# A change to a kernel

A Trainium2 kernel in Tile. Each change is traced through the code before it is run; then its result is given, and at the end why.

## The kernel

This version passes the check below. Parts that the changes do not touch are left out, as marked.

~~~python
from contextlib import ExitStack
import concourse.bass as bass
import concourse.tile as tile
from concourse import mybir
from concourse.masks import make_identity
from concourse._compat import with_exitstack
FP = mybir.dt.float32
AF = mybir.ActivationFunctionType
ALU = mybir.AluOpType
AX = mybir.AxisListType
PSUM = bass.MemoryType.PSUM
DRAM = bass.MemoryType.DRAM
P = 128
BK = 512
HEAD = 8
GRP = 4
SLOT = 32
KS = 16
I32 = mybir.dt.int32
U32 = mybir.dt.uint32
FR = mybir.dt.float32r
MAX_LOGIT = 75
HI = -4096
def _cuts(n, w):
    return [(s, min(w, n - s)) for s in range(0, n, w)]
@with_exitstack
# ... lines 27 to 48 left out
):
    nc = tc.nc
    N, C = x.shape
    assert C == P
    HD = wq.shape[0]
    assert HD == C * HEAD
    KC = HD // P
    NG = C // GRP
    rows = _cuts(N, P)
    NT = len(rows)
    NF = N // P
    REM = N - NF * P
    cols = _cuts(N, BK)
    NC = len(cols)
    assert NC <= 6
    EPS = 1e-5
    const = ctx.enter_context(tc.tile_pool(name="const", bufs=1))
    keep = ctx.enter_context(tc.tile_pool(name="keep", bufs=1))
    dram = ctx.enter_context(tc.tile_pool(name="dram", bufs=1, space=DRAM))
    ident = const.tile([P, P], FP, name="ident")
    make_identity(nc, ident)
    ones = const.tile([P, P], FP, name="ones")
    nc.gpsimd.memset(ones, 1.0)
    eps = const.tile([P, 1], FP, name="eps")
    nc.gpsimd.memset(eps, EPS)
    x_sb = keep.tile([P, NT, C], FP, name="x_sb")
    deg = keep.tile([P, NT], FP, name="deg")
    nc.gpsimd.memset(deg, 1.0)
    adjT = dram.tile([N, N], FP, name="adjT")
    nbr = keep.tile([P, NT, KS], I32, name="nbr")
    nval = keep.tile([P, NT, KS], FP, name="nval")
    nc.gpsimd.memset(nval, 0.0)
    amin = keep.tile([P, NT], FP, name="amin")
    nc.gpsimd.memset(amin, 0.0)
    ovf = keep.tile([1, 1], I32, name="ovf")
    few = keep.tile([P, 1], FP, name="few")
    def neighbours(t, sz, a):
        nc.vector.tensor_reduce(amin[:sz, t : t + 1], a[:sz], axis=AX.X, op=ALU.min)
        yield
        for i in range(0, KS, 8):
            v = nval[:sz, t, i : i + 8]
            nc.vector.max(v, a[:sz])
            yield
            nc.vector.max_index(nbr[:sz, t, i : i + 8].bitcast(U32), v, a[:sz])
            yield
            if i + 8 < KS:
                nc.vector.match_replace(a[:sz], v, a[:sz], 0.0)
                yield
    def load_rows(eng, dst, src):
        if NF:
            eng.dma_start(dst[:, :NF], src[: NF * P].rearrange("(t p) c -> p t c", p=P))
        if REM:
            eng.dma_start(dst[:REM, NF], src[NF * P :])
    def store_rows(eng, dst, src):
        if NF:
            eng.dma_start(dst[: NF * P].rearrange("(t p) c -> p t c", p=P), src[:, :NF])
        if REM:
            eng.dma_start(dst[NF * P :], src[:REM, NF])
    load_rows(nc.sync, x_sb, x)
    def row_of(pool, src, name):
        r = pool.tile([1, src.shape[0]], FP, name=name)
        nc.sync.dma_start(r, src.rearrange("(o c) -> o c", o=1))
        return r
    def column_of(pool, src, name):
        r = pool.tile([src.shape[0], 1], FP, name=name)
        nc.sync.dma_start(r, src.rearrange("(c o) -> c o", o=1))
        return r
    def transposed(pool, work, ps, src, name):
        r, c = src.shape
        nr, ncc = r // P, c // P
        nat = work.tile([P, nr, c], FP, name=f"{name}_nat", tag="w_nat")
        nc.sync.dma_start(nat, src.rearrange("(t p) c -> p t c", p=P))
        dst = pool.tile([P, ncc, r], FP, name=name)
        for j in range(ncc):
            for i0, iw in _cuts(nr, 4):
                pt = ps.tile([P, BK], FP, name="w_ps", tag="tr")
# ... lines 125 to 130 left out
    def norm_relu(pool, ps, name):
        h = pool.tile([P, NT, C], FP, name=f"h_{name}")
        hT = pool.tile([C, N], FP, name=f"hT_{name}")
        mv = pool.tile([P, NT, 2], FP, name=f"mv_{name}")
        nc.gpsimd.memset(mv, 1.0)
        for t, (_, sz) in enumerate(rows):
            st = pool.tile([P, nc.vector.BN_STATS_DIM], FP, name="ln_st", tag="ln_st", bufs=3)
            nc.vector.bn_stats(st[:sz], x_sb[:sz, t])
            nc.vector.bn_aggr(mv[:sz, t], st[:sz])
        rstd = pool.tile([P, NT], FP, name=f"rstd_{name}")
        nc.scalar.activation(rstd, mv[:, :, 1], AF.Sqrt, bias=eps)
        nc.vector.reciprocal(rstd, rstd)
        for t, (_, sz) in enumerate(rows):
# ... lines 144 to 148 left out
        for t0, tw in _cuts(NT, 4):
            pt = ps.tile([P, BK], FP, name="ln_ps", tag="tr")
# ... lines 151 to 159 left out
    with ExitStack() as ph:
        lp = ph.enter_context(tc.tile_pool(name="l0", bufs=1))
        ap = ph.enter_context(tc.tile_pool(name="l0_adj", bufs=3))
        tp = ph.enter_context(tc.tile_pool(name="l0_adjT", bufs=3))
        ps = ph.enter_context(tc.tile_pool(name="l0_ps", bufs=4, space=PSUM))
        pm = ph.enter_context(tc.tile_pool(name="l0_pm", bufs=2, space=PSUM))
        w0_sb = lp.tile([C, C], FP, name="w0_sb")
        nc.sync.dma_start(w0_sb, w0)
        b0_sb = row_of(lp, b0, "b0_sb")
        for t, (r0, sz) in enumerate(rows):
            a = ap.tile([P, N], FP, name="a_nat")
            nc.sync.dma_start(a[:sz], adj[r0 : r0 + sz])
            nc.vector.reduce_sum(deg[:sz, t : t + 1], a[:sz], axis=AX.X)
            at = tp.tile([P, NT, P], FP, name="a_tr")
            for m0, mw in _cuts(NT, 4):
                pt = ps.tile([P, 4, P], FP, name="a_ps", tag="tr")
# ... lines 176 to 188 left out
        dinv = lp.tile([P, NT], FP, name="dinv")
# ... lines 190 to 192 left out
        fc = lp.tile([P, NT, C], FP, name="fc")
        for t, (r0, sz) in enumerate(rows):
            pf = pm.tile([P, C], FP, name="fc_ps", tag="mm")
# ... lines 196 to 198 left out
        for t, (r0, sz) in enumerate(rows):
            at = tp.tile([P, NT, P], FP, name="a_tr")
            load_rows(nc.sync, at[:, :, :sz], adjT[:, r0 : r0 + sz])
            po = pm.tile([P, C], FP, name="l0_o", tag="mm")
# ... lines 203 to 209 left out
    VW = HEAD + 1
    QKV = 3 * HEAD + 1
    q_at, k_at, v_at = (slice(i * HEAD, (i + 1) * HEAD) for i in range(3))
    qkv_c = dram.tile([P, N + 1, QKV], FP, name="qkv_c")
    o_c = dram.tile([P, N, HEAD], FP, name="o_c")
    KW = NF * P + P
    q_n = dram.tile([N, C, HEAD], FP, name="q_n")
    kv_n = dram.tile([N, C, 2 * HEAD], FP, name="kv_n")
    more_n = dram.tile([N, C, VW], FP, name="more_n")
    o_g = dram.tile([NG, P, GRP * NT * VW], FP, name="o_g")
    def runs(d, t0, n=P):
        sh, r = d * N % P, d * N // P + t0
        if sh + n <= P:
            return [(0, n, sh, r)]
        return [(0, P - sh, sh, r), (P - sh, n, 0, r + 1)]
    def from_heads(eng, dst, src, d, t0, nt, n=P):
        for p0, p1, c, r in runs(d, t0, n):
            eng.dma_start(dst[p0:p1], src[c : c + p1 - p0, r : r + nt])
    def to_heads(eng, dst, src, d, t0, nt, n=P):
        for p0, p1, c, r in runs(d, t0, n):
            eng.dma_start(dst[c : c + p1 - p0, r : r + nt], src[p0:p1])
    top = keep.tile([P, 4], FP, name="top")
    x1_d = dram.tile([N, C], FP, name="x1_d")
    store_rows(nc.sync, x1_d, x_sb)
    with ExitStack() as ph:
        lp = ph.enter_context(tc.tile_pool(name="l1p", bufs=1))
        wk_pool = ph.enter_context(tc.tile_pool(name="l1w", bufs=2))
        op = ph.enter_context(tc.tile_pool(name="l1o", bufs=2))
        ps = ph.enter_context(tc.tile_pool(name="l1p_ps", bufs=2, space=PSUM))
        pm = ph.enter_context(tc.tile_pool(name="l1p_pm", bufs=6, space=PSUM))
        def by_head(src, name, bound=None):
            nat = wk_pool.tile([P, KC, C], FP, name=f"{name}_nat", tag="w_nat")
            nc.sync.dma_start(nat, src.rearrange("(t p) c -> p t c", p=P))
            if bound is not None:
                sq = wk_pool.tile([P, KC, C], FP, name="sq")
                n2 = wk_pool.tile([P, KC], FP, name="n2")
# ... lines 246 to 248 left out
            dst = lp.tile([P, HEAD, C], FP, name=name)
            for i0, iw in _cuts(KC, 4):
                pt = ps.tile([P, BK], FP, name="w_ps", tag="tr")
# ... lines 252 to 263 left out
        _, hT = norm_relu(lp, ps, "1")
        zero = lp.tile([P, QKV], FP, name="zero")
        nc.gpsimd.memset(zero, 0.0)
        nc.sync.dma_start(qkv_c[:, N], zero)
        for c0, cw in cols:
            ot = op.tile([P, BK, QKV], FP, name="qkv")
            nc.gpsimd.memset(ot[:, :, 3 * HEAD :], 1.0)
            for i in range(3):
                for e in range(HEAD):
                    pq = pm.tile([P, BK], FP, name="qkv_ps", tag="mm")
# ... lines 274 to 283 left out
    def load_wo(lp, wk_pool, ps, tag):
        wo_nat = wk_pool.tile([P, HD], FP, name="wo_nat", tag=tag)
        nc.sync.dma_start(wo_nat, wo)
        wo_h = wo_nat.rearrange("p (c k) -> p k c", k=HEAD)
        woT = lp.tile([P, HEAD, C], FP, name="woT")
        for k0, kw in _cuts(HEAD, 4):
            pt = ps.tile([P, 4, C], FP, name="wo_ps", tag="tr")
            for k in range(kw):
                nc.tensor.transpose(pt[:, k], wo_h[:, k0 + k], ident)
            nc.vector.tensor_copy(woT[:, k0 : k0 + kw], pt[:, :kw])
        return woT
    def project_out(op, ps, woT, t):
        r0, sz = rows[t]
        o = op.tile([P, P, HEAD], FP, name="o_cr", tag="tmp")
# ... lines 298 to 301 left out
        po = ps.tile([P, C], FP, name="l1_o", tag="tr")
# ... lines 303 to 308 left out
    NB = -(-N // BK)
    BW = -(-N // NB // 2) * 2
    blocks = [min(b * BW, N - BW) for b in range(NB)]
    assert N % 2 == 0
    CH = 3
    with ExitStack() as ph:
        lp = ph.enter_context(tc.tile_pool(name="l1_c", bufs=1))
        knp = ph.enter_context(tc.tile_pool(name="l1_kn", bufs=1))
        kp = ph.enter_context(tc.tile_pool(name="l1_k", bufs=2))
        lg = ph.enter_context(tc.tile_pool(name="l1_lg", bufs=4))
        big = ph.enter_context(tc.tile_pool(name="l1_big", bufs=3))
        tm = ph.enter_context(tc.tile_pool(name="l1_tm", bufs=2))
        sm = ph.enter_context(tc.tile_pool(name="l1_sm", bufs=2))
        ps_l = ph.enter_context(tc.tile_pool(name="l1_psl", bufs=2, space=PSUM))
        ps_o = ph.enter_context(tc.tile_pool(name="l1_pso", bufs=1, space=PSUM))
        ps_t = ph.enter_context(tc.tile_pool(name="l1_pst", bufs=1, space=PSUM))
        LAG = 6
        cw = lp.tile([P, NT, KS], FP, name="c_w")
        HT = 12
        def split(raw, his, los):
            four = knp.tile([P, HT, GRP, 4, HEAD], FP, name="four")[:, : raw.shape[2]]
            f = [four[:, :, :, e].rearrange("p t i k -> p i t k") for e in range(4)]
            for e in his:
                nc.vector.tensor_scalar(
                    f[e].bitcast(I32), raw.bitcast(I32), HI, None, ALU.bitwise_and
                )
            for e in los:
                nc.gpsimd.tensor_tensor(f[e], raw, f[his[0]], ALU.subtract)
            return four
        def prepare(g, got):
            raw = kp.tile([P, GRP, NT, QKV], FP, name="raw")
            rest = kp.tile([P, GRP, SLOT], FP, name="v_rest")
# ... lines 341 to 354 left out
            kT = kp.tile([P, KW], FR, name="kT")
            qT = kp.tile([P, N], FR, name="qT")
            got.append((kT, qT, raw, rest))
            nc.gpsimd.memset(kT[:, NF * P :].bitcast(FP), 0.0)
            for at, his, los, dst in ((k_at, (0, 1), (2, 3), kT), (q_at, (0, 2), (1, 3), qT)):
                for m0, mw in _cuts(NT, 4):
# ... lines 361 to 364 left out
                    pt = ps_t.tile([P, BK], FP, name="f_ps", tag="tr")
# ... lines 366 to 382 left out
        def sums(g, oT):
            ro = lp.tile([P, NT, GRP, VW], FP, name="o_raw")
            for m0, mw in _cuts(NT, 4):
                pt = ps_t.tile([P, 4, GRP, SLOT], FP, name="o_ps", tag="tr")
# ... lines 387 to 402 left out
        def by_node(g):
            raw = big.tile([P, GRP, NT, QKV], FP, name="n_raw", tag="big")
            for i in range(GRP):
                from_heads(nc.sync, raw[:, i], qkv_c, g * GRP + i, 0, NT)
            yield "loaded"
            kv = lp.tile([P, NT, GRP, 2, HEAD], FP, name="n_kv", tag="n_kv")
            qn = lp.tile([P, NT, GRP, HEAD], FP, name="n_q")
            for dst, src in (
                (kv[:, :, :, 0], k_at),
                (kv[:, :, :, 1], v_at),
                (qn, q_at),
            ):
                nc.gpsimd.tensor_copy(dst, raw[:, :, :, src].rearrange("p i t k -> p t i k"))
                yield
            yield
            hs = slice(g * GRP, (g + 1) * GRP)
            store_rows(
                nc.sync,
                kv_n[:, hs].rearrange("n i k -> n (i k)"),
                kv.rearrange("p t i e k -> p t (i e k)"),
            )
            store_rows(
                nc.sync, q_n[:, hs].rearrange("n i k -> n (i k)"), qn.rearrange("p t i k -> p t (i k)")
            )
            yield
        def search(t):
            r0, sz = rows[t]
            a = big.tile([P, N], FP, name="an", tag="big")
            nc.sync.dma_start(a[:sz], adj[r0 : r0 + sz])
            yield "loaded"
            yield from neighbours(t, sz, a)
        def ahead(gens):
            gens = list(gens)
            next(gens[0])
            yield
            for a, b in zip(gens, gens[1:] + [None]):
                for n, _ in enumerate(a):
                    yield
                    if n == 0 and b is not None:
                        next(b)
                        yield
        S = 2
        def from_neighbours():
            nc.scalar.activation(cw, nval, AF.Exp, scale=2.0)
# ... lines 447 to 449 left out
            todo = [(t, s0) for t in range(NT) for s0 in range(0, KS, S)]
            qs, kvs, cs, accs = {}, {}, {}, {}
            def load(b):
                t, s0 = todo[b]
                r0, sz = rows[t]
                if s0 == 0:
                    qs[t] = tm.tile([P, C, HEAD], FP, name="c_q", tag="c_q")
                    nc.sync.dma_start(qs[t][:sz], q_n[r0 : r0 + sz])
                kvs[b] = big.tile([P, S, C, 2, HEAD], FP, name="c_kv", tag="big")
                for e in range(S):
                    nc.gpsimd.indirect_dma_start(
                        out=kvs[b][:sz, e].rearrange("p c e k -> p (c e k)"),
                        out_offset=None,
                        in_=kv_n.rearrange("n c k -> n (c k)"),
                        in_offset=bass.IndirectOffsetOnAxis(
                            ap=nbr[:sz, t, s0 + e : s0 + e + 1], axis=0
                        ),
                    )
            def logits(b):
                t, s0 = todo[b]
                sz = rows[t][1]
                cs[b] = sm.tile([P, S, C], FP, name="c_c")
                for e in range(S):
                    z = tm.tile([P, C, HEAD], FP, name="c_z", tag="tmp")
                    nc.vector.tensor_tensor(
                        z[:sz], kvs[b][:sz, e, :, 0], qs[t][:sz], ALU.mult
                    )
                    yield
                    nc.vector.reduce_sum(cs[b][:sz, e], z[:sz], axis=AX.X)
                    yield
            def values(b):
                t, s0 = todo[b]
                r0, sz = rows[t]
                c, kv = cs.pop(b), kvs.pop(b)
                if s0 == 0:
                    accs[t] = lp.tile([P, C, VW], FP, name="c_acc", tag="n_kv")
                    nc.gpsimd.memset(accs[t], 0.0)
                acc = accs[t]
                nc.vector.tensor_tensor(
                    c[:sz], c[:sz], cw[:sz, t, s0 : s0 + S, None].to_broadcast([sz, S, C]), ALU.mult
                )
                for e in range(S):
                    z = tm.tile([P, C, HEAD], FP, name="c_z", tag="tmp")
                    nc.vector.tensor_tensor(
                        z[:sz],
                        kv[:sz, e, :, 1],
                        c[:sz, e, :, None].to_broadcast([sz, C, HEAD]),
                        ALU.mult,
                    )
                    yield
                    nc.vector.tensor_tensor(
                        acc[:sz, :, :HEAD], acc[:sz, :, :HEAD], z[:sz], ALU.add
                    )
                    nc.vector.tensor_tensor(
                        acc[:sz, :, HEAD], acc[:sz, :, HEAD], c[:sz, e], ALU.add
                    )
                    yield
                if s0 + S == KS:
                    nc.sync.dma_start(more_n[r0 : r0 + sz], acc[:sz])
            load(0)
            yield
            for b in range(len(todo) + 1):
# ... lines 512 to 516 left out
                if b:
                    yield from values(b - 1)
                if b < len(todo):
                    sz = rows[todo[b][0]][1]
                    nc.scalar.activation(cs[b][:sz], cs[b][:sz], AF.Exp, scale=2.0)
        def normalise(g):
            w = GRP * VW
            ro = tm.tile([P, NT, GRP, VW], FP, name="r_raw", tag="tmp")
            co = tm.tile([P, NT, GRP, VW], FP, name="r_more", tag="c_q")
            flat = ro.rearrange("p t i k -> p (t i k)")
            nc.sync.dma_start(flat[:, : NF * w], o_g[g, :, : NF * w])
            if REM:
                nc.sync.dma_start(flat[:REM, NF * w :], o_g[g, :REM, NF * w :])
            hs = slice(g * GRP, (g + 1) * GRP)
            load_rows(
                nc.sync,
                co.rearrange("p t i k -> p t (i k)"),
                more_n[:, hs].rearrange("n i k -> n (i k)"),
            )
            yield
            yield
            yield
            rs = sm.tile([P, NT, GRP], FP, name="r_rs")
            on = lp.tile([P, GRP, NT, HEAD], FP, name="r_on")
            for t0, nt, sz in ((0, NF, P), (NF, 1, REM)):
                if not (nt and sz):
                    continue
                ts = slice(t0, t0 + nt)
                nc.vector.tensor_tensor(ro[:sz, ts], ro[:sz, ts], co[:sz, ts], ALU.add)
                nc.vector.reciprocal(rs[:sz, ts], ro[:sz, ts, :, HEAD])
                nc.vector.tensor_tensor(
                    on[:sz, :, ts].rearrange("p i t k -> p t i k"),
                    ro[:sz, ts, :, :HEAD],
                    rs[:sz, ts, :, None].to_broadcast([sz, nt, GRP, HEAD]),
                    ALU.mult,
                )
                for i in range(GRP):
                    to_heads(nc.sync, o_c, on[:sz, i, ts], g * GRP + i, t0, nt, sz)
                yield
        woT = load_wo(lp, big, ps_t, "big")
        def by_turns(a, b):
            gens = [a, b]
            while gens:
                for gen in list(gens):
                    try:
                        next(gen)
                        yield
                    except StopIteration:
                        gens.remove(gen)
        first = by_turns(
            ahead(search(t) for t in range(NT)), ahead(by_node(g) for g in range(NG))
        )
        beside = [(from_neighbours(), -1)]
        done = 0
        for t, (r0, sz) in enumerate(rows):
# ... lines 572 to 576 left out
        def step(gens, summed):
            while gens and gens[0][1] < summed:
                try:
                    next(gens[0][0])
                    return True
                except StopIteration:
                    gens.pop(0)
        def run(gen):
            for _ in gen:
                pass
        items = [(t, i) for t in range(NF) for i in range(GRP)] + ([(NF, 0)] if REM else [])
        last_t = items[-1][0]
        waiting = []
        def times_values(at_least):
            while len(waiting) > at_least:
# ... lines 592 to 595 left out
                if t == 0:
                    accs.append(ps_o.tile([P, BK], FP, name="acc"))
# ... lines 598 to 611 left out
                if t == last_t:
                    if b == 0:
                        oTs.append(kp.tile([P, N], FP, name="oT", bufs=1))
# ... lines 615 to 619 left out
        got, oTs, accs = [], [], []
        soon = []
        with tc.manual_schedule():
# ... lines 623 to 626 left out
            for n, (o, k) in enumerate(_cuts(len(stream), CH)):
                s = ps_l.tile([P, CH, BK], FP, name="sT")
                p = lg.tile([P, CH, BW], FP, name="p")
# ... lines 630 to 668 left out
    with ExitStack() as ph:
        gp = ph.enter_context(tc.tile_pool(name="l1g", bufs=1))
        gw = ph.enter_context(tc.tile_pool(name="l1g_w", bufs=2))
        g_l = ph.enter_context(tc.tile_pool(name="l1g_l", bufs=1, space=PSUM))
        g_t = ph.enter_context(tc.tile_pool(name="l1g_t", bufs=1, space=PSUM))
        g_o = ph.enter_context(tc.tile_pool(name="l1g_o", bufs=1, space=PSUM))
        q_f = dram.tile([N, P, HEAD], FP, name="q_f")
        k_f = dram.tile([N, P, HEAD], FP, name="k_f")
        v_f = dram.tile([N, P, VW], FP, name="v_f")
        o_f = dram.tile([N, P, HEAD], FP, name="o_f")
        nc.vector.tensor_reduce(
            top[:, 2:3], nval.rearrange("p t k -> p (t k)"), axis=AX.X, op=ALU.max
# ... lines 681 to 683 left out
        more_than = gp.tile([P, 1], FP, name="more_than")
        nc.vector.tensor_reduce(more_than, nval[:, :, KS - 1], axis=AX.X, op=ALU.max)
        nc.vector.tensor_tensor(top[:, 3:4], top[:, 3:4], more_than, ALU.max)
        pt = g_t.tile([P, BK], FP, name="g_tr", tag="tr")
        nc.tensor.transpose(pt[:4, :P], top, ident)
        t4 = gp.tile([4, 1], FP, name="top4")
        nc.vector.tensor_reduce(t4, pt[:4, :P], axis=AX.X, op=ALU.max)
        pt = g_t.tile([P, BK], FP, name="g_tr", tag="tr")
        nc.tensor.transpose(pt[:1, :4], t4, ident[:4, :4])
        bnd = gp.tile([1, 6], FP, name="bound")
# ... lines 694 to 704 left out
        pt = g_t.tile([P, BK], FP, name="g_tr", tag="tr")
# ... lines 706 to 708 left out
        flag = gp.tile([1, 2], I32, name="flag")
# ... lines 710 to 715 left out
        with tc.For_i(0, once):
            for r0, sz in rows:
                for at, dst in ((0, q_f), (HEAD, k_f), (2 * HEAD, v_f)):
                    b = gw.tile([P, P, dst.shape[2]], FP, name="bounce", tag="b")
# ... lines 720 to 723 left out
        def flat(src):
            return src.rearrange("r c h -> (r c) h")
        with tc.For_i(0, heads) as d:
            nat = []
            for src in (q_f, k_f, v_f):
                a = gp.tile([P, NT, src.shape[2]], FP, name=f"g_nat{len(nat)}")
# ... lines 730 to 733 left out
            kT = gp.tile([HEAD, N], FP, name="g_kT")
            for t, (r0, sz) in enumerate(rows):
                pt = g_t.tile([P, BK], FP, name="g_tr", tag="tr")
                nc.tensor.transpose(pt[:HEAD, :sz], k[:sz, t], ident[:sz, :sz])
                nc.vector.tensor_copy(kT[:, r0 : r0 + sz], pt[:HEAD, :sz])
            o = gp.tile([P, NT, HEAD], FP, name="g_o")
            for t, (r0, sz) in enumerate(rows):
                an = gw.tile([P, N], FP, name="g_adj")
                nc.sync.dma_start(an[:sz], adj[r0 : r0 + sz])
                pt = g_t.tile([P, BK], FP, name="g_tr", tag="tr")
                nc.tensor.transpose(pt[:HEAD, :sz], q[:sz, t], ident[:sz, :sz])
                qT = gw.tile([HEAD, P], FP, name="g_qT")
                nc.vector.tensor_copy(qT[:, :sz], pt[:HEAD, :sz])
                pl = g_l.tile([P, NC, BK], FP, name="g_l")
# ... lines 748 to 754 left out
                mx = gw.tile([P, 1], FP, name="g_mx")
# ... lines 756 to 758 left out
                po = g_o.tile([P, VW], FP, name="g_acc")
                for m, (m0, mz) in enumerate(rows):
                    pt = g_t.tile([P, BK], FP, name="g_tr", tag="tr")
# ... lines 762 to 764 left out
                    pT = gw.tile([P, P], FP, name="g_pT")
# ... lines 766 to 769 left out
                rs = gw.tile([P, 1], FP, name="g_rs")
# ... lines 771 to 773 left out
        with tc.For_i(0, once):
            for r0, sz in rows:
                b = gw.tile([P, P, HEAD], FP, name="bounce", tag="b")
# ... lines 777 to 783 left out
    with ExitStack() as ph:
        lp = ph.enter_context(tc.tile_pool(name="l2", bufs=1))
        wk_pool = ph.enter_context(tc.tile_pool(name="l2w", bufs=2))
        ap = ph.enter_context(tc.tile_pool(name="l2_adj", bufs=4))
        ps = ph.enter_context(tc.tile_pool(name="l2_ps", bufs=2, space=PSUM))
# ... lines 789 to 796 left out
        di = lp.tile([P, NT], FP, name="di")
# ... lines 798 to 800 left out
        diB = lp.tile([P, N], FP, name="diB")
        for t, (r0, sz) in enumerate(rows):
            dg = lp.tile([P, P], FP, name="dg", tag="dg", bufs=2)
            nc.vector.tensor_scalar_mul(dg[:sz, :sz], ident[:sz, :sz], di[:sz, t : t + 1])
            pd = ps.tile([P, BK], FP, name="d_ps", tag="tr")
            nc.tensor.matmul(pd[:, :sz], ones[:sz], dg[:sz, :sz], start=True, stop=True)
            nc.scalar.copy(diB[:, r0 : r0 + sz], pd[:, :sz])
        ag = lp.tile([C, N], FP, name="ag")
        with tc.tile_pool(name="l2_pa", bufs=1, space=PSUM) as pa:
            pg = pa.tile([C, NC, BK], FP, name="pg")
            for t, (r0, sz) in enumerate(rows):
                a = ap.tile([P, N], FP, name="a2")
# ... lines 813 to 822 left out
        y = lp.tile([C, N], FP, name="y2")
        st = lp.tile([C, NC, nc.vector.BN_STATS_DIM], FP, name="bn_st")
        for c, (c0, cw) in enumerate(cols):
            py = ps.tile([P, BK], FP, name="y_ps", tag="tr")
# ... lines 827 to 834 left out
        mv = lp.tile([C, 2], FP, name="bn_mv")
        nc.vector.bn_aggr(mv, st.rearrange("p c k -> p (c k)"))
        rstd = lp.tile([C, 1], FP, name="bn_rstd")
        nc.scalar.activation(rstd, mv[:, 1:2], AF.Sqrt, bias=eps)
        nc.vector.reciprocal(rstd, rstd)
        for c, (c0, cw) in enumerate(cols):
# ... lines 841 to 843 left out
            for t, (r0, sz) in enumerate(rows):
                if c0 <= r0 < c0 + cw:
                    pt = ps.tile([P, BK], FP, name="y_tr", tag="tr")
                    nc.tensor.transpose(pt[:sz, :C], y[:, r0 : r0 + sz], ident)
                    nc.vector.tensor_tensor(x_sb[:sz, t], x_sb[:sz, t], pt[:sz, :C], ALU.add)
    gate_d = dram.tile([N + 1, 2 * C], FP, name="gate_d")
    with ExitStack() as ph:
        lp = ph.enter_context(tc.tile_pool(name="l3", bufs=1))
        w3_sb = lp.tile([C, C], FP, name="w3_sb")
# ... lines 853 to 855 left out
        bn = lp.tile([P, NT, C], FP, name="bn")
        more = lp.tile([P, NT, C], FP, name="more")
        nc.gpsimd.memset(more, 0.0)
        with tc.tile_pool(name="l3w", bufs=1) as wk_pool, tc.tile_pool(
            name="l3_pw", bufs=4, space=PSUM
        ) as ps, tc.tile_pool(name="l3_tab", bufs=4) as tp:
            w1T = transposed(lp, wk_pool, ps, w1, "w1T")
            h, hT = norm_relu(lp, ps, "3")
            for t, (r0, sz) in enumerate(rows):
                pw = ps.tile([P, BK], FP, name="ab_ps", tag="tr")
# ... lines 866 to 875 left out
                g = tp.tile([P, 2, C], FP, name="tab")
# ... lines 877 to 880 left out
            z = tp.tile([1, 2 * C], FP, name="tab_z")
            nc.vector.memset(z, 0.0)
            nc.sync.dma_start(gate_d[N : N + 1], z)
        def gated(pool, t, sz, idx, val, k):
            g = pool.tile([P, k, 2 * C], FP, name="g")
            for i in range(k):
                nc.gpsimd.indirect_dma_start(
                    out=g[:sz, i],
                    out_offset=None,
                    in_=gate_d,
                    in_offset=bass.IndirectOffsetOnAxis(ap=idx[:sz, i : i + 1], axis=0),
                )
            z = pool.tile([P, k, C], FP, name="z")
            nc.vector.tensor_tensor(
                z[:sz], g[:sz, :, :C], bn[:sz, t][:, None].to_broadcast([sz, k, C]), ALU.add
            )
            nc.scalar.activation(z[:sz], z[:sz], AF.Sigmoid)
            c = pool.tile([P, k], FP, name="c")
            nc.vector.reduce_sum(c[:sz], z[:sz], axis=AX.X)
            nc.vector.tensor_tensor(c[:sz], c[:sz], val[:sz], ALU.mult)
            nc.vector.tensor_tensor(
                z[:sz], g[:sz, :, C:], c[:sz, :, None].to_broadcast([sz, k, C]), ALU.mult
            )
            return z
        nc.vector.tensor_scalar_mul(
            nval.rearrange("p t k -> p (t k)"), nval.rearrange("p t k -> p (t k)"), few
        )
        with tc.tile_pool(name="l3_more", bufs=2) as mp, tc.tile_pool(
            name="l3_once", bufs=1
        ) as m1, tc.tile_pool(name="l3_mps", bufs=1, space=PSUM) as ps:
            revj = m1.tile([P, N], FP, name="revj")
            last = m1.tile([P, NT], FP, name="last")
            count = m1.tile([P, NT], FP, name="count")
# ... lines 914 to 916 left out
            with tc.For_i(0, nc.values_load(ovf, min_val=0, max_val=1)):
                ri = mp.tile([P, N], I32, name="key")
                nc.gpsimd.iota(ri, pattern=[[-1, N]], base=N, channel_multiplier=0)
                nc.vector.tensor_copy(revj, ri)
                for t, (r0, sz) in enumerate(rows):
                    key = mp.tile([P, N], FP, name="key")
# ... lines 923 to 925 left out
            most = mp.tile([P, 1], FP, name="most")
            nc.vector.tensor_reduce(most, count, axis=AX.X, op=ALU.max)
            pt = ps.tile([P, BK], FP, name="most_ps")
            nc.tensor.transpose(pt[:1, :P], most, ident)
            n_f = mp.tile([1, 1], FP, name="n_f")
            nc.vector.tensor_reduce(n_f, pt[:1, :P], axis=AX.X, op=ALU.max)
            nc.vector.tensor_scalar_add(n_f, n_f, 7.0)
            n_i = mp.tile([1, 1], I32, name="n_i")
# ... lines 934 to 936 left out
            with tc.For_i(0, rounds):
                for t, (r0, sz) in enumerate(rows):
                    key = mp.tile([P, N], FP, name="key")
# ... lines 940 to 946 left out
                    m = mp.tile([P, 8], FP, name="key_m")
                    nc.vector.max(m[:sz], key[:sz])
                    nc.vector.tensor_copy(last[:sz, t : t + 1], m[:sz, 7:8])
                    f = mp.tile([P, 8], FP, name="col_f")
                    idx = mp.tile([P, 8], I32, name="idx")
                    ent = mp.tile([P, 8], I32, name="ent")
                    val = mp.tile([P, 8], FP, name="val")
                    nc.vector.tensor_scalar(f[:sz], m[:sz], -1.0, float(N), ALU.mult, ALU.add)
                    nc.vector.tensor_copy(idx[:sz], f[:sz])
                    row = mp.tile([P, 1], I32, name="row_i")
                    nc.gpsimd.iota(row, pattern=[[0, 1]], base=r0, channel_multiplier=1)
                    base = mp.tile([P, 1], FP, name="row_f")
# ... lines 959 to 973 left out
                    z = gated(mp, t, sz, idx, val, 8)
                    e = mp.tile([P, C], FP, name="extra")
# ... lines 976 to 979 left out
        gp = ph.enter_context(tc.tile_pool(name="l3_g", bufs=4))
        sm = ph.enter_context(tc.tile_pool(name="l3_sm", bufs=2))
        ps = ph.enter_context(tc.tile_pool(name="l3_ps", bufs=3, space=PSUM))
        pm = ph.enter_context(tc.tile_pool(name="l3_pm", bufs=3, space=PSUM))
        for t, (r0, sz) in enumerate(rows):
            z = gated(gp, t, sz, nbr[:, t], nval[:, t], KS)
            pu = ps.tile([C, P], FP, name="sup_ps")
            for i in range(KS):
                nc.tensor.matmul(
                    pu[:, :sz], z[:sz, i], ident[:sz, :sz], start=i == 0, stop=False
                )
            nc.tensor.matmul(pu[:, :sz], more[:sz, t], ident[:sz, :sz], start=False, stop=True)
            su = sm.tile([C, P], FP, name="sup")
            nc.scalar.copy(su[:, :sz], pu[:, :sz])
            po = pm.tile([P, C], FP, name="l3_o")
            nc.tensor.matmul(po[:sz], su[:, :sz], w3_sb, start=True, stop=False)
            nc.tensor.matmul(po[:sz], ones[0:1, :sz], b3_sb, start=False, stop=True)
            ot = sm.tile([P, C], FP, name="o3")
            nc.vector.tensor_tensor(ot[:sz], x_sb[:sz, t], po[:sz], ALU.add)
            nc.sync.dma_start(out[r0 : r0 + sz], ot[:sz])
_INS = [
# ... lines 1001 to 1004 left out
def kernel(**inputs):
# ... lines 1006 to 1012 left out
    for name in _INS:
        a = _np.ascontiguousarray(inputs[name])
        arrays[f"in_{name}_dram"] = a
        args.append(
            nc.dram_tensor(
# ... lines 1018 to 1020 left out
    args.append(
        nc.dram_tensor("out_0_dram", inputs["x"].shape, FP, kind="ExternalOutput").ap()
# ... lines 1023 to 1028 left out
~~~

## The check

Each version is built for the chip and then run in the instruction-level simulator with its race detector on. The run must end, and the outputs must be finite and agree with the reference within bounds. A version can fail by a data race, a semaphore race, a deadlock, NaN or inf, wrong values, a read of memory that it has not written, or a refusal by the build. The simulator fills memory that was never written with NaN and refuses most reads of bytes that still belong to an earlier tile. Tile gives a tile its slot at its first write; tiles of one tag take their slots in the order in which the code first writes them, while other ready work may be reordered; a deadlock over slots is found when the kernel is built. The race detector takes semaphore waits and drains, with what follows from them, as order. Queue order serves between TensorE's matmuls and transposes, except in the row-tile case below; on another engine it does not order a compute instruction's write after an earlier compute instruction's read, whatever the distance. It also counts as data races, when nothing orders them, two engines on one PSUM bank and 32-partition quadrant, reads included; two matmuls from different row tiles of one tiling mode into one bank and quadrant; and two Pool instructions in which different Q7 cores both read or both write the same 16 partitions, the cores being counted from each operand's start partition. A wait on an engine's compute instruction covers its earlier compute instructions. Most reads of SBUF or PSUM bytes last written under another tensor's name are refused, padding included.

## Change 1, to the kernel above

~~~diff
--- before.py
+++ after.py
@@ -16,6 +16,7 @@
 GRP = 4
 SLOT = 32
 KS = 16
+ROOM = (16, 9, 8, 7, 7, 7, 6, 6, 6, 5, 5, 5, 5, 4, 4, 4, 4, 3, 3, 3, 2, 2)
 I32 = mybir.dt.int32
 U32 = mybir.dt.uint32
 FR = mybir.dt.float32r
@@ -61,6 +62,7 @@
     cols = _cuts(N, BK)
     NC = len(cols)
     assert NC <= 6
+    assert NT == len(ROOM)
     EPS = 1e-5
     const = ctx.enter_context(tc.tile_pool(name="const", bufs=1))
     keep = ctx.enter_context(tc.tile_pool(name="keep", bufs=1))
@@ -75,9 +77,19 @@
     deg = keep.tile([P, NT], FP, name="deg")
     nc.gpsimd.memset(deg, 1.0)
     adjT = dram.tile([N, N], FP, name="adjT")
-    nbr = keep.tile([P, NT, KS], I32, name="nbr")
-    nval = keep.tile([P, NT, KS], FP, name="nval")
-    nc.gpsimd.memset(nval, 0.0)
+    REC = 2 * KS + 1
+    rec = keep.tile([P, NT, REC], I32, name="rec")
+    nc.gpsimd.memset(rec.bitcast(FP), 0.0)
+    nbr = rec[:, :, :KS]
+    nval = rec.bitcast(FP)[:, :, KS : 2 * KS]
+    for t, (r0, _) in enumerate(rows):
+        nc.gpsimd.iota(rec[:, t, 2 * KS :], pattern=[[0, 1]], base=r0, channel_multiplier=1)
+    srt = keep.tile([P, NT, REC], I32, name="srt")
+    nc.gpsimd.memset(srt.bitcast(FP), 0.0)
+    s_nbr, s_row = srt[:, :, :KS], srt[:, :, 2 * KS :]
+    s_val = srt.bitcast(FP)[:, :, KS : 2 * KS]
+    list_d = dram.tile([N, REC], I32, name="list_d")
+    full = keep.tile([P, 1], FP, name="full")
     amin = keep.tile([P, NT], FP, name="amin")
     nc.gpsimd.memset(amin, 0.0)
     ovf = keep.tile([1, 1], I32, name="ovf")
@@ -441,35 +453,110 @@
                     if n == 0 and b is not None:
                         next(b)
                         yield
+        def in_order():
+            B = KS + 1
+            cnt = sm.tile([P, NT], FP, name="s_cnt")
+            on = lp.tile([P, NT, KS], FP, name="s_on", tag="r_on")
+            nc.vector.tensor_scalar(on, nval, 0.0, None, ALU.is_gt)
+            nc.vector.reduce_sum(cnt, on, axis=AX.X)
+            ki = tm.tile([P, B, NT], I32, name="s_ki", tag="tmp")
+            nc.gpsimd.iota(ki, pattern=[[-1, B], [0, NT]], base=KS, channel_multiplier=0)
+            ui = tm.tile([P, P], I32, name="s_ui", tag="c_q")
+            nc.gpsimd.iota(ui, pattern=[[1, P]], base=0, channel_multiplier=-1)
+            yield
+            up = tm.tile([P, P], FP, name="s_up", tag="c_q")
+            nc.vector.tensor_copy(up, ui)
+            nc.vector.tensor_scalar(up, up, 0.0, None, ALU.is_gt)
+            is_in = tm.tile([P, B, NT], FP, name="s_in", tag="tmp")
+            nc.vector.tensor_copy(is_in, ki)
+            nc.vector.tensor_tensor(
+                is_in, is_in, cnt[:, None].to_broadcast([P, B, NT]), ALU.is_equal
+            )
+            flat_in = is_in.rearrange("p b t -> p (b t)")
+            yield
+            W = B * NT
+            pt = ps_t.tile([P, BK], FP, name="s_tot", tag="tr")
+            nc.tensor.matmul(pt[:, :W], ones, flat_in, start=True, stop=True)
+            acc = [big.tile([P, W], FP, name=f"s_acc{i}", tag="big") for i in range(2)]
+            nc.vector.memset(acc[0][:, :1], 0.0)
+            nc.vector.tensor_copy(acc[0][:, 1:], pt[:, : W - 1])
+            pt = ps_t.tile([P, BK], FP, name="s_pre", tag="tr")
+            nc.tensor.matmul(pt[:, :W], up, flat_in, start=True, stop=True)
+            yield
+            a, b = acc
+            w = 1
+            while w < W:
+                nc.vector.tensor_copy(b[:, :w], a[:, :w])
+                nc.vector.tensor_tensor(b[:, w:], a[:, w:], a[:, : W - w], ALU.add)
+                a, b = b, a
+                w *= 2
+                yield
+            nc.vector.tensor_tensor(a, a, pt[:, :W], ALU.add)
+            nc.vector.tensor_tensor(a, a, flat_in, ALU.mult)
+            place = sm.tile([P, NT], FP, name="s_place")
+            nc.vector.reduce_sum(
+                place, a.rearrange("p (b t) -> p t b", t=NT), axis=AX.X
+            )
+            at = sm.tile([P, NT], I32, name="s_at")
+            nc.vector.tensor_copy(at, place)
+            yield
+            for t, (_, sz) in enumerate(rows):
+                nc.gpsimd.indirect_dma_start(
+                    out=list_d,
+                    out_offset=bass.IndirectOffsetOnAxis(ap=at[:sz, t : t + 1], axis=0),
+                    in_=rec[:sz, t],
+                    in_offset=None,
+                )
+                if t % 2:
+                    yield
+            load_rows(nc.sync, srt, list_d)
+            for _ in range(4):
+                yield
+            over = lp.tile([P, NT, KS], FP, name="s_over", tag="r_on")
+            nc.gpsimd.memset(over, 0.0)
+            for t, room in enumerate(ROOM):
+                c0 = min(room, KS - 1)
+                nc.gpsimd.tensor_copy(over[:, t, c0:], s_val[:, t, c0:])
+            yield
+            nc.vector.tensor_reduce(
+                full, over.rearrange("p t k -> p (t k)"), axis=AX.X, op=ALU.max
+            )
+            yield
         S = 2
         def from_neighbours():
-            nc.scalar.activation(cw, nval, AF.Exp, scale=2.0)
+            nc.scalar.activation(cw, s_val, AF.Exp, scale=2.0)
             yield
             yield
             nc.vector.tensor_scalar_add(cw, cw, -1.0)
-            todo = [(t, s0) for t in range(NT) for s0 in range(0, KS, S)]
+            todo = [(t, s0, w) for t in range(NT) for s0, w in _cuts(ROOM[t], S)]
             qs, kvs, cs, accs = {}, {}, {}, {}
+            done = []
             def load(b):
-                t, s0 = todo[b]
+                t, s0, w = todo[b]
                 r0, sz = rows[t]
                 if s0 == 0:
                     qs[t] = tm.tile([P, C, HEAD], FP, name="c_q", tag="c_q")
-                    nc.sync.dma_start(qs[t][:sz], q_n[r0 : r0 + sz])
+                    nc.gpsimd.indirect_dma_start(
+                        out=qs[t][:sz].rearrange("p c k -> p (c k)"),
+                        out_offset=None,
+                        in_=q_n.rearrange("n c k -> n (c k)"),
+                        in_offset=bass.IndirectOffsetOnAxis(ap=s_row[:sz, t], axis=0),
+                    )
                 kvs[b] = big.tile([P, S, C, 2, HEAD], FP, name="c_kv", tag="big")
-                for e in range(S):
+                for e in range(w):
                     nc.gpsimd.indirect_dma_start(
                         out=kvs[b][:sz, e].rearrange("p c e k -> p (c e k)"),
                         out_offset=None,
                         in_=kv_n.rearrange("n c k -> n (c k)"),
                         in_offset=bass.IndirectOffsetOnAxis(
-                            ap=nbr[:sz, t, s0 + e : s0 + e + 1], axis=0
+                            ap=s_nbr[:sz, t, s0 + e : s0 + e + 1], axis=0
                         ),
                     )
             def logits(b):
-                t, s0 = todo[b]
+                t, s0, w = todo[b]
                 sz = rows[t][1]
                 cs[b] = sm.tile([P, S, C], FP, name="c_c")
-                for e in range(S):
+                for e in range(w):
                     z = tm.tile([P, C, HEAD], FP, name="c_z", tag="tmp")
                     nc.vector.tensor_tensor(
                         z[:sz], kvs[b][:sz, e, :, 0], qs[t][:sz], ALU.mult
@@ -478,18 +565,23 @@
                     nc.vector.reduce_sum(cs[b][:sz, e], z[:sz], axis=AX.X)
                     yield
             def values(b):
-                t, s0 = todo[b]
+                t, s0, w = todo[b]
                 r0, sz = rows[t]
                 c, kv = cs.pop(b), kvs.pop(b)
                 if s0 == 0:
                     accs[t] = lp.tile([P, C, VW], FP, name="c_acc", tag="n_kv")
-                    nc.gpsimd.memset(accs[t], 0.0)
                 acc = accs[t]
                 nc.vector.tensor_tensor(
-                    c[:sz], c[:sz], cw[:sz, t, s0 : s0 + S, None].to_broadcast([sz, S, C]), ALU.mult
+                    c[:sz, :w],
+                    c[:sz, :w],
+                    cw[:sz, t, s0 : s0 + w, None].to_broadcast([sz, w, C]),
+                    ALU.mult,
                 )
-                for e in range(S):
-                    z = tm.tile([P, C, HEAD], FP, name="c_z", tag="tmp")
+                for e in range(w):
+                    first = s0 + e == 0
+                    z = acc[:, :, :HEAD]
+                    if not first:
+                        z = tm.tile([P, C, HEAD], FP, name="c_z", tag="tmp")
                     nc.vector.tensor_tensor(
                         z[:sz],
                         kv[:sz, e, :, 1],
@@ -497,6 +589,9 @@
                         ALU.mult,
                     )
                     yield
+                    if first:
+                        nc.vector.tensor_copy(acc[:sz, :, HEAD], c[:sz, e])
+                        continue
                     nc.vector.tensor_tensor(
                         acc[:sz, :, :HEAD], acc[:sz, :, :HEAD], z[:sz], ALU.add
                     )
@@ -504,8 +599,18 @@
                         acc[:sz, :, HEAD], acc[:sz, :, HEAD], c[:sz, e], ALU.add
                     )
                     yield
-                if s0 + S == KS:
-                    nc.sync.dma_start(more_n[r0 : r0 + sz], acc[:sz])
+                if s0 + w == ROOM[t]:
+                    done.append(t)
+            def store():
+                while done:
+                    t = done.pop()
+                    sz = rows[t][1]
+                    nc.gpsimd.indirect_dma_start(
+                        out=more_n.rearrange("n c k -> n (c k)"),
+                        out_offset=bass.IndirectOffsetOnAxis(ap=s_row[:sz, t], axis=0),
+                        in_=accs.pop(t)[:sz].rearrange("p c k -> p (c k)"),
+                        in_offset=None,
+                    )
             load(0)
             yield
             for b in range(len(todo) + 1):
@@ -514,11 +619,16 @@
                     yield
                 if b < len(todo):
                     yield from logits(b)
+                store()
                 if b:
                     yield from values(b - 1)
                 if b < len(todo):
-                    sz = rows[todo[b][0]][1]
-                    nc.scalar.activation(cs[b][:sz], cs[b][:sz], AF.Exp, scale=2.0)
+                    t, _, w = todo[b]
+                    sz = rows[t][1]
+                    nc.scalar.activation(cs[b][:sz, :w], cs[b][:sz, :w], AF.Exp, scale=2.0)
+            store()
+            yield
+            yield
         def normalise(g):
             w = GRP * VW
             ro = tm.tile([P, NT, GRP, VW], FP, name="r_raw", tag="tmp")
@@ -566,7 +676,7 @@
         first = by_turns(
             ahead(search(t) for t in range(NT)), ahead(by_node(g) for g in range(NG))
         )
-        beside = [(from_neighbours(), -1)]
+        beside = [(in_order(), -1), (from_neighbours(), -1)]
         done = 0
         for t, (r0, sz) in enumerate(rows):
             need = min((((r0 + sz) * P - 1) // N) // GRP, NG - 1)
@@ -677,13 +787,11 @@
         v_f = dram.tile([N, P, VW], FP, name="v_f")
         o_f = dram.tile([N, P, HEAD], FP, name="o_f")
         nc.vector.tensor_reduce(
-            top[:, 2:3], nval.rearrange("p t k -> p (t k)"), axis=AX.X, op=ALU.max
+            top[:, 2:3], nval, axis=AX.XY, op=ALU.max
         )
         nc.vector.tensor_reduce(top[:, 3:4], amin, axis=AX.X, op=ALU.min)
         nc.vector.tensor_scalar_mul(top[:, 3:4], top[:, 3:4], -1.0)
-        more_than = gp.tile([P, 1], FP, name="more_than")
-        nc.vector.tensor_reduce(more_than, nval[:, :, KS - 1], axis=AX.X, op=ALU.max)
-        nc.vector.tensor_tensor(top[:, 3:4], top[:, 3:4], more_than, ALU.max)
+        nc.vector.tensor_tensor(top[:, 3:4], top[:, 3:4], full, ALU.max)
         pt = g_t.tile([P, BK], FP, name="g_tr", tag="tr")
         nc.tensor.transpose(pt[:4, :P], top, ident)
         t4 = gp.tile([4, 1], FP, name="top4")
@@ -847,6 +955,7 @@
                     nc.tensor.transpose(pt[:sz, :C], y[:, r0 : r0 + sz], ident)
                     nc.vector.tensor_tensor(x_sb[:sz, t], x_sb[:sz, t], pt[:sz, :C], ALU.add)
     gate_d = dram.tile([N + 1, 2 * C], FP, name="gate_d")
+    own_d = dram.tile([N, 2 * C], FP, name="own_d")
     with ExitStack() as ph:
         lp = ph.enter_context(tc.tile_pool(name="l3", bufs=1))
         w3_sb = lp.tile([C, C], FP, name="w3_sb")
@@ -881,8 +990,8 @@
             z = tp.tile([1, 2 * C], FP, name="tab_z")
             nc.vector.memset(z, 0.0)
             nc.sync.dma_start(gate_d[N : N + 1], z)
-        def gated(pool, t, sz, idx, val, k):
-            g = pool.tile([P, k, 2 * C], FP, name="g")
+        def gated(pool, own, sz, idx, val, k):
+            g = pool.tile([P, KS, 2 * C], FP, name="g")[:, :k]
             for i in range(k):
                 nc.gpsimd.indirect_dma_start(
                     out=g[:sz, i],
@@ -890,21 +999,19 @@
                     in_=gate_d,
                     in_offset=bass.IndirectOffsetOnAxis(ap=idx[:sz, i : i + 1], axis=0),
                 )
-            z = pool.tile([P, k, C], FP, name="z")
+            z = pool.tile([P, KS, C], FP, name="z")[:, :k]
             nc.vector.tensor_tensor(
-                z[:sz], g[:sz, :, :C], bn[:sz, t][:, None].to_broadcast([sz, k, C]), ALU.add
+                z[:sz], g[:sz, :, :C], own[:sz, None].to_broadcast([sz, k, C]), ALU.add
             )
             nc.scalar.activation(z[:sz], z[:sz], AF.Sigmoid)
-            c = pool.tile([P, k], FP, name="c")
+            c = pool.tile([P, KS], FP, name="c")[:, :k]
             nc.vector.reduce_sum(c[:sz], z[:sz], axis=AX.X)
             nc.vector.tensor_tensor(c[:sz], c[:sz], val[:sz], ALU.mult)
             nc.vector.tensor_tensor(
                 z[:sz], g[:sz, :, C:], c[:sz, :, None].to_broadcast([sz, k, C]), ALU.mult
             )
             return z
-        nc.vector.tensor_scalar_mul(
-            nval.rearrange("p t k -> p (t k)"), nval.rearrange("p t k -> p (t k)"), few
-        )
+        nc.vector.tensor_scalar_mul(s_val, s_val, few)
         with tc.tile_pool(name="l3_more", bufs=2) as mp, tc.tile_pool(
             name="l3_once", bufs=1
         ) as m1, tc.tile_pool(name="l3_mps", bufs=1, space=PSUM) as ps:
@@ -925,7 +1032,7 @@
                     nc.vector.reduce_sum(count[:sz, t : t + 1], key[:sz], axis=AX.X)
             most = mp.tile([P, 1], FP, name="most")
             nc.vector.tensor_reduce(most, count, axis=AX.X, op=ALU.max)
-            pt = ps.tile([P, BK], FP, name="most_ps")
+            pt = ps.tile([P, BK], FP, name="most_ps", tag="most_ps")
             nc.tensor.transpose(pt[:1, :P], most, ident)
             n_f = mp.tile([1, 1], FP, name="n_f")
             nc.vector.tensor_reduce(n_f, pt[:1, :P], axis=AX.X, op=ALU.max)
@@ -971,32 +1078,62 @@
                         )
                     nc.vector.tensor_scalar(m[:sz], m[:sz], 0.0, None, ALU.is_gt)
                     nc.vector.tensor_tensor(val[:sz], val[:sz], m[:sz], ALU.mult)
-                    z = gated(mp, t, sz, idx, val, 8)
+                    z = gated(mp, bn[:, t], sz, idx, val, 8)
                     e = mp.tile([P, C], FP, name="extra")
                     nc.vector.reduce_sum(
                         e[:sz], z[:sz].rearrange("p k c -> p c k"), axis=AX.X
                     )
                     nc.vector.tensor_tensor(more[:sz, t], more[:sz, t], e[:sz], ALU.add)
+            with tc.For_i(0, nc.values_load(ovf, min_val=0, max_val=1)):
+                for t, (r0, sz) in enumerate(rows):
+                    pt = ps.tile([P, BK], FP, name="more_ps", tag="most_ps")
+                    nc.tensor.transpose(pt[:, :sz], more[:sz, t], ident[:sz, :sz])
+                    mT = mp.tile([C, P], FP, name="more_T")
+                    nc.vector.tensor_copy(mT[:, :sz], pt[:, :sz])
+                    pt = ps.tile([P, BK], FP, name="more_ps", tag="most_ps")
+                    nc.tensor.matmul(pt[:sz, :C], mT[:, :sz], w3_sb, start=True, stop=True)
+                    nc.vector.tensor_tensor(x_sb[:sz, t], x_sb[:sz, t], pt[:sz, :C], ALU.add)
+        store_rows(nc.sync, own_d[:, :C], bn)
+        store_rows(nc.sync, own_d[:, C:], x_sb)
         gp = ph.enter_context(tc.tile_pool(name="l3_g", bufs=4))
+        ready = []
+        def scatter():
+            t, ot = ready.pop(0)
+            sz = rows[t][1]
+            nc.gpsimd.indirect_dma_start(
+                out=out,
+                out_offset=bass.IndirectOffsetOnAxis(ap=s_row[:sz, t], axis=0),
+                in_=ot[:sz],
+                in_offset=None,
+            )
         sm = ph.enter_context(tc.tile_pool(name="l3_sm", bufs=2))
         ps = ph.enter_context(tc.tile_pool(name="l3_ps", bufs=3, space=PSUM))
         pm = ph.enter_context(tc.tile_pool(name="l3_pm", bufs=3, space=PSUM))
-        for t, (r0, sz) in enumerate(rows):
-            z = gated(gp, t, sz, nbr[:, t], nval[:, t], KS)
+        for t, (_, sz) in enumerate(rows):
+            row = bass.IndirectOffsetOnAxis(ap=s_row[:sz, t], axis=0)
+            own = gp.tile([P, 2 * C], FP, name="own")
+            nc.gpsimd.indirect_dma_start(
+                out=own[:sz], out_offset=None, in_=own_d, in_offset=row
+            )
+            k = ROOM[t]
+            z = gated(gp, own[:, :C], sz, s_nbr[:, t], s_val[:, t, :k], k)
             pu = ps.tile([C, P], FP, name="sup_ps")
-            for i in range(KS):
+            for i in range(k):
                 nc.tensor.matmul(
-                    pu[:, :sz], z[:sz, i], ident[:sz, :sz], start=i == 0, stop=False
+                    pu[:, :sz], z[:sz, i], ident[:sz, :sz], start=i == 0, stop=i == k - 1
                 )
-            nc.tensor.matmul(pu[:, :sz], more[:sz, t], ident[:sz, :sz], start=False, stop=True)
             su = sm.tile([C, P], FP, name="sup")
             nc.scalar.copy(su[:, :sz], pu[:, :sz])
             po = pm.tile([P, C], FP, name="l3_o")
             nc.tensor.matmul(po[:sz], su[:, :sz], w3_sb, start=True, stop=False)
             nc.tensor.matmul(po[:sz], ones[0:1, :sz], b3_sb, start=False, stop=True)
-            ot = sm.tile([P, C], FP, name="o3")
-            nc.vector.tensor_tensor(ot[:sz], x_sb[:sz, t], po[:sz], ALU.add)
-            nc.sync.dma_start(out[r0 : r0 + sz], ot[:sz])
+            ot = gp.tile([P, C], FP, name="o3")
+            nc.vector.tensor_tensor(ot[:sz], own[:sz, C:], po[:sz], ALU.add)
+            ready.append((t, ot))
+            if t >= 2:
+                scatter()
+        scatter()
+        scatter()
 _INS = [
     "x", "adj", "L0_gnn_W", "L0_gnn_b", "L1_gnn_Wq", "L1_gnn_Wk", "L1_gnn_Wv", "L1_gnn_Wo",
     "L2_gnn_W_n", "L2_gnn_b_n", "L2_gnn_W_c", "L2_gnn_b_c", "L2_gnn_gamma", "L2_gnn_beta",
~~~

### Trace

1. Hunks in order.
- `ROOM`, a 22-entry constant, with `assert NT == len(ROOM)`.
- `nbr` and `nval` become slices of one `rec` [P, NT, 33]. New: `srt`, `list_d`, `full`, and an iota of row numbers.
- New generator `in_order`: tags "r_on", "tmp", "c_q", "big"; `ps_t` tag "tr"; `sm` tiles `s_cnt`, `s_place`, `s_at`.
- `from_neighbours`: walks sorted tiles with per-tile widths; `q_n` gathered, `more_n` scattered; the memset of `acc` is gone.
- `beside` gets `in_order()` first.
- `top` uses `AX.XY` and `full`; `more_than` is gone.
- L3: `own_d`; `gated` takes `own`, with tiles sized KS; `few` scales `s_val`; a new `For_i` adds `more` through W3 into `x_sb`; the output is scattered.

2. Sizes. `ROOM` has 1+1+1+3+3+4+4+3+2 = 22 entries, so the assert needs N in 2689..2816. The value of N is not printed. With 2708 for the hand runs, NF = 21, REM = 20, and the last `sz` is 20. W = 17*22 = 374 columns, 1496 B, within one 2 KiB PSUM bank.

3. `rec`: is every byte written before the scatter? `nc.gpsimd.memset(rec.bitcast(FP), 0.0)` covers all 33 words, the iota writes word 32, and `neighbours` writes words 0..15 and 16..31 on rows below `sz`. Each `max` and `max_index` output is still a run of 8 contiguous 4-byte elements. Everything is under the name `rec`. Closed by the memset.

4. Ranking arithmetic. `ki[p,b,t]` = 16-b, so column b*22+t marks nodes with count 16-b in tile t. `ones` gives column totals on all partitions. `acc[0][:, 1:]` takes `pt[:, : W - 1]` with a zero in column 0, making an exclusive shift. `up[p,j]` is 1 for j > p, so the second matmul counts lower partitions strictly.
The scan: w=1 gives b[0]=a[0] and b[1:]=a[1:]+a[:-1]; w=16 is a middle pass; w=256 is the last, making 9 passes, each with a `yield`.
Do the 108 unused rows of tile 21 spoil ranks? They have count 0 and fall in column 16*22+21 = 373, the last. Totals of column 373 are dropped, and those rows lie above partition 19. Valid nodes get distinct places 0..2707. All sums are integers far below 2^24, exact in fp32. Masking with `flat_in` and summing leaves one nonzero term.

5. Operands. `tensor_tensor(a, a, pt[:, :W], ALU.add)` has one PSUM input, and the PSUM skill page allows VectorE at most one. The Pool instructions touch SBUF only. The new DMAs have DRAM or SBUF ends. Indirect DMA is issued from GpSimd, with int32 on both sides of `list_d`. Scatter indices are unique, as the DMA skill page requires for a plain indirect scatter.

6. `srt`: 21 full tiles and 20 rows are loaded by `load_rows(nc.sync, srt, list_d)`; the other 108 rows keep the memset. Every row of `list_d` is written, because step 4 gives a permutation of 0..2707. `list_d` is a Tile tensor, so scatter-to-load order is tracked.

7. Capacity flag. `c0 = min(room, KS - 1)` copies from column 15 for tile 0, from 5 for tile 9, and from 2 for tile 21. A positive value there makes `full` positive, and it takes `more_than`'s place in `top[:, 3:4]`. For tile 0 this is the old test of the 16th entry; sorting puts any count-16 node either in tile 0 or in a tile whose room is smaller. Truncated tiles therefore raise the same flag. `full` is written on all P rows before `top` reads it.

8. `from_neighbours` accumulators. Tile 0 has 8 blocks of 2; tile 1 (room 9) has w = 2,2,2,2,1; tile 21 has one block. With `first`, the product goes directly to `acc[:sz, :, :8]` and column 8 is copied from `c`, so the removed memset leaves no unread hole. Only `[:sz, :w]` of `c` is read, and `logits` and Exp wrote exactly that.
Slot of tag "n_kv", one buffer: after `values` of a tile's last block, `done` holds t. The next trip calls `store()` before `values(b - 1)` first writes the next accumulator. For single-block tiles 20 and 21 this holds each trip. The last is caught by `store()` after the loop. The slot release precedes the next first write.

9. Tag "big", 3 buffers: `s_acc0` and `s_acc1` live through the scan, and `load(0)` comes after `in_order` ends because `step` runs only `gens[0]`. "c_q" holds `ui` and `up`, two buffers. "tmp" holds `ki` and `is_in`, two buffers; their successors come later in the same list. `s_on` is dead before `s_over`.

10. `ps_t` has `bufs=1`, and `s_pre` is held from its matmul over nine scan passes until the add. Could `prepare` or `sums` write another "tr" tile within that window? If so, TensorE would wait for the later add, while VectorE might sit ahead of it on that tile's copy, forming a cycle. `step` returns `True` after one move, so turns can be mixed with a second list such as `soon`. The calls are in left-out lines 630 to 668, and the bodies of `prepare` and `sums` are partly left out. Printed lines show no such interleaving, but nothing printed excludes it. This stays an open risk.

11. SBUF in the L1 phase after the change, in bytes, rounded to 32: const 1056; keep 11264+2912+2912+320 = 17408; `lp` 1408+3168+5632+2816+4096+2816 = 19936; `four` 6144; `kp` 2*(8800+512+11264+10848)+10848 = 73696; `lg` 21760; `big` 49152; `tm` 16384; `sm` 2*(1024+352+288) = 3328. Sum 208864, against about 212992 usable by the SBUF skill page: 4128 left. If "r_on" were not shared with the `on` tile, 1408 more still fits. Unseen tiles in left-out lines could change this.

12. L3. `own_d` gets `bn` and `x_sb` by two `store_rows`, all N rows and both halves, before the `own` gather. The `For_i` on `ovf` adds `more` @ W3 to `x_sb` in original order, before that store; `x_sb` at t, `mT` and both PSUM tiles are each written before use. The second `most_ps` tile waits for the copy of the first, which is earlier in the code, so no slot cycle arises. If the flag zeroes `s_val` through `few` as it did `nval`, the overflow path supplies every edge; the setting of `few` is in left-out lines.

13. `gated` with k from 16 down to 2: g, z and c are sliced to k, idx columns 0..k-1 are read, and `val` is `[:, :k]`. PSUM group: `start=i == 0`, `stop=i == k - 1`, so the first matmul clears the bits. The scatter lags by two: t=2 sends 0, t=21 sends 19, and two calls send 20 and 21. `ot` is in a pool of 4 buffers with at most 3 live. Every row of `out` is written once.

14. `AX.XY` over [P, 22, 16] replaces a merge that the stride of 33 no longer allows; the output is [P, 1]. A free-dimension reduction is what VectorE does.

15. Weighing. Ranking, gathers, scatters and accumulators all close on printed lines. The riskiest new access is the `more_n` scatter with its one-buffer accumulator, closed by `store()` before `values(b - 1)`. The one open place is the long hold of `s_pre` in the single "tr" slot, which would be a deadlock if a left-out turn falls inside it; the tight space total comes second. The forecast is a pass, with deadlock as the main alternative.

Verdict before the run: it passes the check (chance of passing: 63 in 100).

### Result

The version deadlocked.

~~~text
DeadlockException: Deadlock detected!
Tile f_ps_10615 (needed by I-10616, InstMatmult from kernel.py::380) is waiting for a slot of tag 'tr' of pool 'l1_pst' (bufs=1); all of that tag's slots are held by s_pre_10515.
If the tiles on a line above must be live at the same time, raise bufs= for their tag or give some of them another tag.
  line 1161, in kernel: with _tile.TileContext(nc) as tc:
~~~

## Trying a fix

Step 10 found this fault. `s_pre_10515` is the second `pt` of `in_order`, and `f_ps_10615` is a later tile of `prepare`. Both want the one slot of 'tr' in 'l1_pst'. The repair must empty `s_pre` before the next `yield`.

~~~diff
--- before.py
+++ after.py
@@ -483,4 +483,6 @@
             pt = ps_t.tile([P, BK], FP, name="s_pre", tag="tr")
             nc.tensor.matmul(pt[:, :W], up, flat_in, start=True, stop=True)
+            pre = lp.tile([P, W], FP, name="s_pre_sb", tag="r_on")
+            nc.vector.tensor_copy(pre, pt[:, :W])
             yield
             a, b = acc
@@ -492,5 +494,5 @@
                 w *= 2
                 yield
-            nc.vector.tensor_tensor(a, a, pt[:, :W], ALU.add)
+            nc.vector.tensor_tensor(a, a, pre, ALU.add)
             nc.vector.tensor_tensor(a, a, flat_in, ALU.mult)
             place = sm.tile([P, NT], FP, name="s_place")
~~~

Both 'tr' tiles of `in_order` now end in the turn that writes them. The copy takes 374*4 = 1496 bytes in tag "r_on", below the 2816 bytes of `on` in `normalise`, so space should not grow. `s_on` is dead by then, and `s_over` comes after the add. The new risk is "r_on" held across the scan's turns. Other tags so held, "big" and "tmp", and a later failure that the deadlock hid, weigh more. Chance of passing: 69 in 100.

The patched version passed the check.

The pass confirms that `s_pre` held over the scan's turns was the fault, and that "r_on" can carry the copy; the patched version was not run on a chip. The patch cures the fault and keeps the ranking, at the price of one more VectorE copy. Issuing the second matmul after the scan, in the turn of the add, would also keep the tile within one turn; that was not tried.

## Why change 1 failed

The first two parts come from the slot rules of the check. Before the change there was no `in_order`, so this one-slot tag had no tile of its kind waiting across a scan.

On a chip. The build stops while the instructions are being ordered, so no program exists and nothing reaches a chip.

The trace in hindsight. Step 10 reached the real place, asked the right question and described the cycle, then left it an open risk with "Printed lines show no such interleaving". The calls of `step` are indeed left out, but the printed lines point to such interleaving. `in_order` sits in `beside`, `step` returns after a single `next`, and the issue loop runs under `with tc.manual_schedule()`. The write and the read of `s_pre` stand ten yields apart, one before the loop and nine in it, and a `yield` in these generators lets other work in. Step 15 then ranked the deadlock below a pass.

The counts of 22 entries, W = 374 and nine scan passes hold on a recount. The tight space named in step 15 is no fault: the patched version still builds with its copy of `s_pre` in "r_on".

To carry over. When a generator that is interleaved with other work holds a tile across a `yield`, check whether the other work can first write tiles of the same tag before the tile's last read, and whether the tag has a free slot for them. If it has none, end the tile's use before the `yield` by copying it out, write it later, or give it a slot of its own where the memory has room.
